# A change to a kernel

A Trainium2 kernel in raw Bass for eight cores. Each change is traced through the code before it is run; then its result is given, and at the end why.

## The inputs

From the reference program:

~~~python
kernel_name = 'mk_recurrent_d1_jaxref_1024_bcd5c4'
~~~

The reference program's inputs, by name, type and shape, before any split over the cores:

~~~text
L0_attn_x: float32 [2, 8192, 1024]
L0_attn_ln_w: float32 [1024]
L0_attn_ln_b: float32 [1024]
L0_attn_A_log: float32 [1024, 16]
L0_attn_B_mat: float32 [1024, 16]
L0_attn_C_mat: float32 [1024, 16]
L0_attn_D_vec: float32 [1024]
L0_attn_out_w: float32 [1024, 1024]
L0_attn_out_b: float32 [1024]
L0_attn_ln2_w: float32 [1024]
L0_attn_ln2_b: float32 [1024]
L0_attn_ffn1_w: float32 [4096, 1024]
L0_attn_ffn1_b: float32 [4096]
L0_attn_ffn2_w: float32 [1024, 4096]
L0_attn_ffn2_b: float32 [1024]
L0_ffn_Wr: float32 [1024, 8]
L0_ffn_rb: float32 [8]
L0_ffn_W1: float32 [8, 1024, 2048]
L0_ffn_W2: float32 [8, 2048, 1024]
L0_ffn_W3: float32 [8, 1024, 2048]
L0_ffn_Ws1: float32 [1024, 2048]
L0_ffn_Ws2: float32 [2048, 1024]
L0_ffn_Ws3: float32 [1024, 2048]
~~~

## The kernel

This version passes the check below. Parts that the changes do not touch are left out, as marked.

~~~python
import numpy as np
import contextlib
import concourse.bass as bass
import concourse.mybir as mybir
from concourse.bass_utils import run_bass_kernel_spmd
from concourse.bass_core_rust import IndirectOffsetOnAxis
F32 = mybir.dt.float32
I32 = mybir.dt.int32
AF = mybir.ActivationFunctionType
OP = mybir.AluOpType
AX = mybir.AxisListType
D = 1024
DG = 8
# ... lines 14 to 17 left out
TOWN = 2048
# ... lines 19 to 29 left out
ITEMS = [("S", g) for g in range(8)]
# ... lines 31 to 33 left out
NI = len(ITEMS)
NB_OF = [8 if k == "M" else 16 for k, _ in ITEMS]
NT_OF = [1 if k == "M" else 2 for k, _ in ITEMS]
FIRST = [sum(NB_OF[:i]) for i in range(NI + 1)]
NBLOCKS = FIRST[NI]
EVN = [sum(NT_OF[:i]) for i in range(NI + 1)]
LANDN = [[sum(1 for j in range(8, i) if NT_OF[j] > t) for i in range(NI + 1)] for t in range(2)]
SMALLN = [sum(n for n, (k, _) in zip(NB_OF[:i], ITEMS) if k == "M") for i in range(NI + 1)]
def transpose_order():
    for it in range(NI):
# ... lines 44 to 51 left out
def ap(handle, offset, pattern):
    return bass.AP(handle, offset, pattern)
def blocks_per_q(it):
    return NB_OF[it] // 4
def last_block(Q):
    it, q = divmod(Q, 4)
    return FIRST[it] + (q + 1) * blocks_per_q(it)
def last_unit(Q):
    return 2 * Q + 2
def unit_of(b):
    it = max(i for i in range(NI) if FIRST[i] <= b)
# ... lines 63 to 65 left out
def side_group(it, i):
    if it + 1 >= NI:
# ... lines 68 to 79 left out
class Chain:
    def __init__(self, sem):
        self.sem = sem
        self.n = 0
    def up(self):
        self.n += 1
        return self.sem
def build_program():
    nc = bass.Bass("TRN2", target_bir_lowering=False)
    def inp(name, shape):
        return nc.dram_tensor(name, shape, F32, kind="ExternalInput")
    dx = inp("x", [TOWN, D])
    dxp = inp("xp", [PRE, D])
    dxT = inp("xT", [D, PRE + TOWN])
# ... lines 94 to 113 left out
    dxn = nc.dram_tensor("xn_d", [TOWN, D], F32)
    drc = nc.dram_tensor("rc_d", [2, PRE + TOWN], F32)
    dsh = nc.dram_tensor("sh_d", [TOWN, D], F32)
    deo = nc.dram_tensor("eo_d", [EOROWS, D], F32)
    dyT = nc.dram_tensor("yT_d", [D, TOWN], F32)
    dxl = nc.dram_tensor("xl_d", [D, PRE + TOWN], F32)
    dout = nc.dram_tensor("out", [TOWN, D], F32, kind="ExternalOutput")
    with contextlib.ExitStack() as ES:
# ... lines 122 to 135 left out
        SC = sbuf("SC", 9216)
# ... lines 137 to 139 left out
        PW = {n: sbuf("P%d" % n, 128) for n in (384, 768, 1536, 3072)}
        Dsb, lnw_c, lnb_c, lnbm = sbuf("Dsb", 8), sbuf("lnw_c", 8), sbuf("lnb_c", 8), sbuf("lnbm", 24)
        ln2w_c, ln2b_c, ffn1b_c = sbuf("ln2w_c", 8), sbuf("ln2b_c", 8), sbuf("ffn1b_c", 32)
        rb_r, mask_r, wr = sbuf("rb_r", 8), sbuf("mask_r", 3), sbuf("wr", 64)
        epsc = sbuf("epsc", 1)
        mv, r1, sq, tv = sbuf("mv", 128), sbuf("r1", 64), sbuf("sq", 64), sbuf("tv", 64)
        nm, bnb = sbuf("nm", 2), sbuf("bnb", 24)
        RCc, RCt = sbuf("RCc", 128), sbuf("RCt", 128)
        LG, SE, M1, M2, MS = (sbuf(n, 128) for n in ("LG", "SE", "M1", "M2", "MS"))
        T1 = sbuf("T1", 128)
        mx, mn, SM = sbuf("mx", 32), sbuf("mn", 32), sbuf("SM", 160)
        WX, WS = sbuf("WX", 32), sbuf("WS", 16)
        PF, BL = sbuf("PF", 32), sbuf("BL", 32)
        PI, WT, TOK = sbuf("PI", 32, I32), sbuf("WT", 92, I32), sbuf("TOK", NBLK, I32)
        PS = ES.enter_context(nc.psum_tensor("PS", [128, 4096], F32))
        def bank(i, lo=0, n=512):
            return PS[:, i * 512 + lo:i * 512 + lo + n]
        def sem(name):
            return ES.enter_context(nc.semaphore(name))
        cst = sem("cst")
        wsA, wsB, wsC = ([sem("ws%s%d" % (c, i)) for i in range(2)] for c in "ABC")
        h_pe, o1_pe, o_pe, sl_r, g_r, t_pe, gt_r = (
            sem(n) for n in ("h_pe", "o1_pe", "o_pe", "sl_r", "g_r", "t_pe", "gt_r"))
# ... lines 163 to 169 stand in the diff
        px_ld, pst_r = [sem("px_ld%d" % i) for i in range(4)], sem("pst_r")
        rv_r, rs_r, rc_r, rct_r, rc_st = (sem(n) for n in ("rv_r", "rs_r", "rc_r", "rct_r", "rc_st"))
        lg_pe, lg_ev, rk_ev, m_r, rk_pe, oh_r, tk_pe, tok_r, wt_r = (
            sem(n) for n in ("lg_pe", "lg_ev", "rk_ev", "m_r", "rk_pe", "oh_r", "tk_pe", "tok_r", "wt_r"))
        wd_r, we_r = sem("wd_r"), sem("we_r")
        land = [sem("land0"), sem("land1")]
        nx_ld, nrc_ld = [sem("nx_ld%d" % i) for i in range(4)], [sem("nrc_ld%d" % i) for i in range(2)]
        nrm_p, nrm_c, nrm_st = sem("nrm_p"), sem("nrm_c"), [sem("nrm_st%d" % i) for i in range(4)]
        xp_ld, pf_done = sem("xp_ld"), sem("pf_done")
        ox_ld = [sem("ox_ld0"), sem("ox_ld1")]
        y_done, ys_r, yst = sem("y_done"), sem("ys_r"), [sem("yst0"), sem("yst1")]
        w1_ld, w2_ld, wo_ld = ([sem("w%s_ld%d" % (c, i)) for i in range(2)] for c in "12o")
        yt_ld, x1_ld, f2b_ld = sem("yt_ld"), [sem("x1_ld%d" % i) for i in range(4)], sem("f2b_ld")
        ob_ld = sem("ob_ld")
        op_pe, x1_r, var2_r, std2_r, xn1_r = (sem(n) for n in ("op_pe", "x1_r", "var2_r", "std2_r", "xn1_r"))
        t1_pe, t1_ev, f1_pe, gl_r, f2a_pe, f2_pe = (
            sem(n) for n in ("t1_pe", "t1_ev", "f1_pe", "gl_r", "f2a_pe", "f2_pe"))
        sf_r, tf3_r, tf4_r = sem("sf_r"), sem("tf3_r"), sem("tf4_r")
        x1b_r, s_ev, c21_r = sem("x1b_r"), sem("s_ev"), sem("c21_r")
        sh_ld, oi = [sem("sh_ld0"), sem("sh_ld1")], sem("oi")
        e1_ld, e2_ld = sem("e1_ld"), sem("e2_ld")
        cmb_r, gs_r, out_r, oc = sem("cmb_r"), sem("gs_r"), sem("out_r"), [sem("oc%d" % i) for i in range(4)]
        NCST = 16 * 15
        WA = [w * UNIT for w in range(2)]
        WB = [(2 + w) * UNIT for w in range(2)]
        WC = [(4 + w) * UNIT for w in range(2)]
        YT, XN1, SH, F2B = 0, 2048, 4096, 6144
        OWN, OWY = 7168, 8192
        NRC = 8192
        ydone_at, normed_at = {}, {}
        def own_x(k):
            ch, dg = divmod(k, DG)
# ... lines 202 to 207 stand in the diff
            for dst, src in ((triu, dtriu), (ones, dones), (ccol, dcol)):
                sp.dma_start(dst[:, :], src.ap()).then_inc(cst, 16)
            for dst, src, n in ((crow, drow, 246), (rb_r, drb, 8), (mask_r, dmask, 3)):
                sp.dma_start(dst[:, :], ap(src, 0, [[0, 128], [1, n]])).then_inc(cst, 16)
            for dst, src in ((Dsb, dD), (lnw_c, dlnw), (lnb_c, dlnb), (ln2w_c, dln2w), (ln2b_c, dln2b)):
                sp.dma_start(dst[:, :], ap(src, 0, [[1, 128], [128, DG]]),
                             allow_slow_non_contiguous=True).then_inc(cst, 16)
            sp.dma_start(ffn1b_c[:, :], ap(dffn1b, 0, [[1, 128], [128, 32]]),
                         allow_slow_non_contiguous=True).then_inc(cst, 16)
            for t in range(NPT):
                if t >= 4:
                    sp.wait_ge(pst_r, t - 3)
                else:
                    sp.wait_ge(cb_r, 1)
                    sp.wait_ge(asig_r, 1)
                o = (t % 4) * 1024
                sp.dma_start(SC[:, o:o + 1024], ap(dxp, t * 128 * D, [[D, 128], [1, D]])).then_inc(px_ld[t % 4], 16)
            def norm_x(c):
                if c >= 4:
                    sp.wait_ge(nrm_st[c % 4], 16 * (c // 4))
                x = (c % 4) * 2048
                sp.dma_start(SC[:, x:x + 2048],
                             ap(dxT, c * 256, [[PRE + TOWN, 128], [128 * (PRE + TOWN), DG], [1, 256]])
                             ).then_inc(nx_ld[c % 4], 16)
            def norm_rc(c):
                if c >= 2:
                    sp.wait_ge(nrm_p, c - 1)
                r = NRC + (c % 2) * 512
                sp.dma_start(SC[:, r:r + 512],
                             ap(drc, c * 256, [[0, 128], [PRE + TOWN, 2], [1, 256]])).then_inc(nrc_ld[c % 2], 16)
            def norm(lo, hi, rc_rows):
                for c in range(lo, lo + 4):
                    norm_x(c)
                sp.wait_ge(rc_st, rc_rows)
# ... lines 242 to 245 left out
                for k in range(4):
                    sp.wait_ge(nrm_st[k], 16 * ((hi - 1 - k) // 4 + 1))
            sp.wait_ge(pst_r, NPT)
            norm(0, 24, 32)
            for dg in range(DG):
                if dg > 0:
                    sp.wait_ge(pf_done, dg)
                sp.dma_start(SC[:, 0:PRE],
                             ap(dxl, dg * 128 * (PRE + TOWN), [[PRE + TOWN, 128], [1, PRE]])).then_inc(xp_ld, 16)
            sp.wait_ge(pf_done, DG)
            norm(24, 32, 64)
            for k in range(2):
                sp.dma_start(SC[:, OWN + k * 512:OWN + (k + 1) * 512], own_x(k)).then_inc(ox_ld[k], 16)
            for k in range(4):
                sp.dma_start(ap(dout, k * 512 * D, [[4 * D, 128], [1, 4 * D]]),
                             ap(dx, k * 512 * D, [[4 * D, 128], [1, 4 * D]])).then_inc(oi, 16)
            for G8 in range(8):
                for q in range(8):
                    QF = G8 * 8 + q
                    w = QF % 2
                    if QF < 2:
                        sp.wait_ge(h_pe, last_block(4 * NI - 2 + QF))
                        sp.dma_start(RING[:, WB[w]:WB[w] + UNIT],
                                     ap(doutw, w * 128 * UNIT, [[UNIT, 128], [1, UNIT]])).then_inc(wo_ld[w], 16)
                    else:
                        sp.wait_ge(f1_pe, (QF - 1) * 2)
                    sp.dma_start(RING[:, WA[w]:WA[w] + UNIT],
                                 ap(dffn1, q * 128 * UNIT, [[UNIT, 128], [1, UNIT]])).then_inc(w1_ld[w], 16)
                    if QF < 2:
                        sp.wait_ge(o_pe, last_unit(4 * NI - 2 + QF))
                    else:
                        sp.wait_ge(f2_pe, (QF - 1) * 2)
                    sp.dma_start(RING[:, WC[w]:WC[w] + UNIT],
                                 ap(dffn2, q * 128 * UNIT, [[UNIT, 128], [1, UNIT]])).then_inc(w2_ld[w], 16)
        def prog_pe(pe):
# ... lines 281 to 299 left out
            def side(it, i):
# ... lines 301 to 307 left out
                if p is not None:
# ... lines 309 to 311 left out
                    for t in range(2):
                        for kc in range(DG):
                            o = kc * 256 + t * 128
                            mm = pe.matmul(bank(7, t * 8, 8), XG[p % 2][:, o:o + 128], wr[:, kc * 8:kc * 8 + 8],
                                           start=(kc == 0), stop=(kc == DG - 1))
# ... lines 317 to 353 left out
            def small_out(it, i):
                Q = it * 4 + i // 2
                w = WC[Q % 2]
                n = SMALLN[it] + i + 1
                if i % 2 == 0:
                    pe.wait_ge(wsC[Q % 2], 16 * (Q // 2 + 1))
# ... lines 360 to 362 left out
                for hc in range(2):
                    for dh in range(2):
                        o = w + (i % 2 * 2 + hc) * 1024 + dh * 512
                        g = GT0 + (n % 2) * 256 + hc * 128
                        mm = pe.matmul(bank(dh), SG[:, g:g + 128], RING[:, o:o + 512],
# ... lines 368 to 378 left out
            def second_products(it, p):
                n = big_before(it) * 8 + p
                b = FIRST[it] + 2 * p
                Q = it * 4 + p // 2
                w = WC[Q % 2] + (p % 2) * 2048
                pe.wait_ge(wsC[Q % 2], 16 * (Q // 2 + 1))
# ... lines 385 to 405 left out
            for it in range(NI):
# ... lines 407 to 410 left out
                for i in range(NB_OF[it]):
                    b = FIRST[it] + i
                    Q = it * 4 + i // bq
                    if i % bq == 0:
                        pe.wait_ge(wsA[Q % 2], 16 * (Q // 2 + 1))
# ... lines 416 to 420 left out
                    for k13, base in ((0, WA[Q % 2]), (1, WB[Q % 2])):
                        if k13 == 1:
# ... lines 423 to 426 left out
                            if i % bq == 0:
                                pe.wait_ge(wsB[Q % 2], 16 * (Q // 2 + 1))
                        for kc in range(DG):
                            if small:
                                o = base + kc * 512 + (i % 2) * 256
                                mm = pe.matmul(bank(7, k13 * 256, 256), xg[:, kc * 256:kc * 256 + 128],
                                               RING[:, o:o + 256], start=(kc == 0), stop=(kc == DG - 1))
                            else:
                                o = base + kc * 512 + (i % 4) * 128
                                mm = pe.matmul(bank(7, k13 * 256, 256), RING[:, o:o + 128],
                                               xg[:, kc * 256:kc * 256 + 256], start=(kc == 0), stop=(kc == DG - 1))
                    mm.then_inc(h_pe, 1)
                    if i == 0:
                        if after_small:
                            small_out(it - 1, 7)
                        elif it > 0:
                            products(first_products(it - 1, 7), o1_pe, it, i)
                            products(second_products(it - 1, 7), o_pe, NI, 0)
                    elif small:
                        side(it, i)
                        small_out(it, i - 1)
                    elif i >= 2 and i % 2 == 0:
                        products(first_products(it, i // 2 - 1), o1_pe, it, i)
                    elif i >= 2:
                        products(second_products(it, i // 2 - 1), o_pe, it, i)
            products(first_products(NI - 1, 7), o1_pe, NI, 0)
            products(second_products(NI - 1, 7), o_pe, NI, 0)
            def outproj(g, t, dh, bk):
                if t == 0 and dh == 0:
                    pe.wait_ge(yt_ld, 16 * (g + 1))
                    if g == 0:
# ... lines 458 to 466 stand in the diff
            def x1_transposes(g, j, bk):
                pe.wait_ge(xn1_r, 2 * g + 2)
                for k in range(2):
                    for t in range(2):
                        o = XN1 + t * 1024 + (2 * j + k) * 128
# ... lines 472 to 478 stand in the diff
            def ffn_products(P, g, p):
                QF = P // 2
                q = P % 16
                pe.wait_ge(sf_r, P + 1)
                pe.wait_ge(tf3_r, P + 1)
                if q == 0 and P > 0:
                    pe.wait_ge(s_ev, P // 16)
                for k in range(3):
                    mm = pe.matmul(bank(4 + k), SS[:, k * 128:k * 128 + 128], TB[:, k * 512:k * 512 + 512],
                                   start=(q == 0), stop=(q == 15))
                mm.then_inc(f2a_pe, 1)
                if g is not None:
                    pe.wait_ge(gl_r, 2 * (g * 16 + p) + 2)
                    ffn_side(g, p)
                w = WC[QF % 2] + (P % 2) * 2048
                pe.wait_ge(w2_ld[QF % 2], 16 * (QF // 2 + 1))
                g1, g2 = G[(2 * P) % 4], G[(2 * P + 1) % 4]
                pe.matmul(bank(0), g1[:, 0:128], RING[:, w:w + 512], start=(q == 0), stop=(q == 15))
                pe.matmul(bank(1), g2[:, 0:128], RING[:, w + 1024:w + 1536], start=(q == 0), stop=(q == 15))
                o = 384 + (P % 2) * 128
                pe.matmul(bank(2), SS[:, o:o + 128], RING[:, w + 1536:w + 2048], start=(q == 0), stop=(q == 15))
                pe.wait_ge(tf4_r, P + 1)
                mm = pe.matmul(bank(3), g2[:, 128:256], TB[:, 1536:2048], start=(q == 0), stop=(q == 15))
                mm.then_inc(f2_pe, 1)
# ... lines 503 to 511 stand in the diff
                    QF = P // 2
                    if p % 2 == 0:
                        pe.wait_ge(w1_ld[QF % 2], 16 * (QF // 2 + 1))
                    if p == 0:
# ... lines 516 to 522 stand in the diff
                    for k in range(2):
                        for kc in range(DG):
                            o = WA[QF % 2] + kc * 512 + ((2 * p + k) % 4) * 128
# ... lines 526 to 531 stand in the diff
        def prog_dve(v):
            dc = Chain(dv)
            def bc(t, off, w, dims):
                return ap(t, off, [[w, 128]] + dims)
            def tile_stats(buf, o, base, col, sem_):
                v.bn_stats(bnb[:, base:base + 6], buf[:, o:o + 512]).then_inc(dc.up(), 1)
                v.bn_stats(bnb[:, base + 6:base + 12], buf[:, o + 512:o + 1024]).then_inc(dc.up(), 1)
                v.wait_ge(dv, dc.n)
                v.bn_aggr(mv[:, 2 * col:2 * col + 2], bnb[:, base:base + 12]).then_inc(sem_, 1)
            def pair_stats(p):
                v.wait_ge(xo_ld[p % 2], 32 * (p // 2 + 1))
                for t in range(2):
                    tile_stats(LAND, ((p % 2) * 2 + t) * 1024, 12 * t, NPT + 2 * p + t, var_r)
            def pair_norm(p):
                c = NPT + 2 * p
                v.wait_ge(std_r, p + 1)
                v.reciprocal(r1[:, c:c + 2], sq[:, c:c + 2]).then_inc(dc.up(), 1)
                v.wait_ge(var_r, 2 * p + 2)
                v.wait_ge(dv, dc.n)
                v.scalar_tensor_tensor(nm[:, :], bc(mv, 2 * c, 128, [[2, 2]]), -1.0, r1[:, c:c + 2],
                                       OP.mult, OP.mult).then_inc(dc.up(), 1)
                v.wait_ge(dv, dc.n)
                for t in range(2):
                    o = ((p % 2) * 2 + t) * 1024
# ... lines 556 to 559 left out
            def scan_constants():
# ... lines 561 to 563 left out
                v.tensor_tensor(CB[:, :], SC[:, 128:256], SC[:, 256:384], OP.mult).then_inc(cb_r, 1)
                v.wait_ge(asig_r, 1)
# ... lines 566 to 580 left out
            def pre_stats(t):
                v.wait_ge(px_ld[t % 4], 16 * (t // 4 + 1))
                tile_stats(SC, (t % 4) * 1024, 12 * (t % 2), t, pst_r)
# ... lines 584 to 588 left out
            def rc_cols(lo, hi, dst):
                n = hi - lo
                v.reciprocal(tv[:, lo:hi], sq[:, lo:hi]).then_inc(dc.up(), 1)
# ... lines 592 to 596 left out
            def scan_steps():
                def norm_piece(c):
                    x3 = bc(SC, (c % 4) * 2048, 9216, [[256, DG], [1, 256]])
# ... lines 600 to 602 left out
                    v.tensor_tensor(x3, x3, bc(SC, r, 9216, [[0, DG], [1, 256]]), OP.mult).then_inc(dc.up(), 1)
                    v.wait_ge(dv, dc.n)
                    v.tensor_tensor(x3, x3, bc(SC, r + 256, 9216, [[0, DG], [1, 256]]), OP.add).then_inc(nrm_p, 1)
# ... lines 606 to 612 left out
                for dg in range(DG):
# ... lines 614 to 616 left out
                    for n in range(NST):
                        l = dg * NST + n
                        T = 6144
                        lo, hi = SC[:, 0:3072], SC[:, 3072:6144]
                        for m in (3072, 1536, 768, 384):
                            if m == 3072:
                                yield 3.4
                                if n == 0:
                                    v.wait_ge(xp_ld, 16 * (dg + 1))
# ... lines 626 to 629 left out
                            v.scalar_tensor_tensor(SC[:, T:T + m], lo, PW[m][:, l:l + 1], hi,
                                                   OP.mult, OP.add).then_inc(dc.up(), 1)
                            v.wait_ge(dv, dc.n)
                            lo, hi = SC[:, T:T + m // 2], SC[:, T + m // 2:T + m]
                        v.tensor_tensor_scan(SC[:, T + 384:T + 768], bc(Asig, l, 128, [[0, 384]]), SC[:, T:T + 384],
# ... lines 635 to 637 left out
                        v.tensor_copy(H0[:, l:l + 1], SC[:, T + 767:T + 768]).then_inc(pf_done if last else dc.up(), 1)
                        if last:
                            v.wait_ge(pf_done, dg + 1)
# ... lines 641 to 652 left out
                for k in range(4 * DG):
                    dg = k % DG
                    x = SC[:, OWN + (k % 2) * 512:OWN + (k % 2) * 512 + 512]
                    y = SC[:, OWY + (k % 2) * 512:OWY + (k % 2) * 512 + 512]
# ... lines 657 to 660 left out
                    v.tensor_scalar(y, x, Dsb[:, dg:dg + 1], None, OP.mult).then_inc(dc.up(), 1)
                    v.wait_ge(dv, dc.n)
                    for n in range(NST):
                        l = dg * NST + n
# ... lines 665 to 881 left out
            for it in range(NI):
                small = ITEMS[it][0] == "M"
                for i in range(NB_OF[it]):
# ... lines 885 to 911 left out
                    if it == 2:
                        if i == 11:
                            v.wait_ge(rs_r, 1)
                            v.reciprocal(r1[:, 0:NPT], sq[:, 0:NPT]).then_inc(dc.up(), 1)
# ... lines 916 to 962 left out
            item_out(NI - 1)
            def x1_half(g, t, dh, bk):
                j = (g % 2) * 2 + t
                o = j * 1024 + dh * 512
                if dh == 0:
                    v.wait_ge(x1_ld[j], 16 * (g // 2 + 1))
                    if g == 0 and t == 0:
                        v.wait_ge(ob_ld, 16)
                v.tensor_tensor(LAND[:, o:o + 512], LAND[:, o:o + 512], SG[:, dh * 512:dh * 512 + 512],
                                OP.add).then_inc(dc.up(), 1)
                v.wait_ge(dv, dc.n)
                v.wait_ge(op_pe, 4 * g + 2 * t + dh + 1)
                v.tensor_tensor(LAND[:, o:o + 512], LAND[:, o:o + 512], bank(bk), OP.add).then_inc(x1_r, 1)
                if dh == 1:
                    v.wait_ge(x1_r, 4 * g + 2 * t + 2)
                    tile_stats(LAND, j * 1024, 12 * t, t, var2_r)
            def x1_norm(g):
                v.wait_ge(std2_r, g + 1)
                v.reciprocal(r1[:, 0:2], sq[:, 0:2]).then_inc(dc.up(), 1)
# ... lines 982 to 988 left out
                for t in range(2):
                    o = ((g % 2) * 2 + t) * 1024
                    v.tensor_scalar(SC[:, XN1 + t * 1024:XN1 + (t + 1) * 1024], LAND[:, o:o + 1024],
                                    r1[:, t:t + 1], nm[:, t:t + 1], OP.mult, OP.add).then_inc(xn1_r, 1)
                v.wait_ge(xn1_r, 2 * g + 2)
                if g == 0:
                    v.wait_ge(f2b_ld, 16)
                for t in range(2):
                    o = ((g % 2) * 2 + t) * 1024
                    v.tensor_tensor(LAND[:, o:o + 1024], LAND[:, o:o + 1024], SC[:, F2B:F2B + 1024],
                                    OP.add).then_inc(x1b_r, 1)
            def combine(g, t):
                tl = 2 * g + t
                o = SH + t * 1024
                v.wait_ge(sh_ld[t], 16 * (g + 1))
                v.wait_ge(e1_ld, 16 * (tl + 1))
                v.scalar_tensor_tensor(SC[:, o:o + 1024], EV[:, 0:1024], WX[:, tl:tl + 1], SC[:, o:o + 1024],
                                       OP.mult, OP.add).then_inc(dc.up(), 1)
                v.wait_ge(dv, dc.n)
                v.wait_ge(e2_ld, 16 * (tl + 1))
                v.scalar_tensor_tensor(SC[:, o:o + 1024], EV[:, 1024:2048], WX[:, NT + tl:NT + tl + 1],
                                       SC[:, o:o + 1024], OP.mult, OP.add).then_inc(cmb_r, 1)
            def group_out(g):
                v.wait_ge(f2_pe, 16 * (g + 1))
                if g < 7:
                    v.wait_ge(t1_pe, 4 * (g + 2))
                q = [SC[:, XN1 + k * 512:XN1 + k * 512 + 512] for k in range(4)]
                quarters(q[0], q[1], q[2], q[3], c21_r, s_ev)
                v.wait_ge(c21_r, g + 1)
                v.wait_ge(s_ev, g + 1)
            def finish(g):
                v.wait_ge(x1b_r, 2 * g + 2)
                v.wait_ge(gs_r, 2 * g + 2)
                for t in range(2):
                    o = ((g % 2) * 2 + t) * 1024
                    x = LAND[:, o:o + 1024]
                    v.tensor_tensor(x, x, SC[:, XN1 + t * 1024:XN1 + (t + 1) * 1024], OP.add).then_inc(dc.up(), 1)
                    v.wait_ge(dv, dc.n)
                    v.tensor_tensor(x, x, SC[:, SH + t * 1024:SH + (t + 1) * 1024], OP.mult).then_inc(out_r, 1)
            for t in range(2):
# ... lines 1029 to 1034 stand in the diff
                    P = g * 16 + p
                    v.wait_ge(gl_r, 2 * P + 2)
                    if P == 0:
                        v.wait_ge(o1_pe, npair)
                        v.wait_ge(o_pe, 8 * NI)
                    else:
                        v.wait_ge(f2a_pe, P)
                        if P > 1:
                            v.wait_ge(f2_pe, P - 1)
                    sums(2 * P, P, sf_r)
                    if g > 0 and p == 0:
# ... lines 1046 to 1052 stand in the diff
                    if p == 11:
                        combine(g, 0)
                    if p == 14:
                        combine(g, 1)
                    scan_some(8.0, NBLOCKS + P)
            group_out(7)
            finish(7)
        def prog_act(s):
            def load_pair(p):
                if p >= 2:
                    s.wait_ge(tr_pe, TR[("x", p - 2, 1, 1)])
                    s.wait_ge(xn_st, 32 * (p - 1))
                for t in range(2):
                    o = ((p % 2) * 2 + t) * 1024
                    s.dma_start(LAND[:, o:o + 1024],
                                ap(dx, (2 * p + t) * 128 * D, [[D, 128], [1, D]])).then_inc(xo_ld[p % 2], 16)
            def store_pair(p):
                for t in range(2):
                    o = ((p % 2) * 2 + t) * 1024
                    s.wait_ge(xn_r, 2 * p + t + 1)
                    s.dma_start(ap(dxn, (2 * p + t) * 128 * D, [[D, 128], [1, D]]),
                                LAND[:, o:o + 1024]).then_inc(xn_st, 16)
            def pair_sqrt(p):
                c = NPT + 2 * p
                s.wait_ge(var_r, 2 * p + 2)
                s.activation(sq[:, c:c + 2], ap(mv, 2 * c + 1, [[128, 128], [2, 2]]), AF.Sqrt,
                             bias=epsc[:, 0:1]).then_inc(std_r, 1)
# ... lines 1080 to 1102 left out
                        dst = ap(deo, (SMALL0 + sl * 128) * D, [[D, 128], [1, D]])
                    s.dma_start(dst, EV[:, t * 1024:(t + 1) * 1024]).then_inc(ev_st[t], 16)
            def norm_out(c):
                x = (c % 4) * 2048
                s.wait_ge(nrm_p, c + 1)
                for dg in range(DG):
                    o = x + dg * 256
                    bias = lnbm[:, (c // 8) * 8 + dg:(c // 8) * 8 + dg + 1] if c < 24 else lnb_c[:, dg:dg + 1]
                    s.activation(SC[:, o:o + 256], SC[:, o:o + 256], AF.Identity, bias=bias,
                                 scale=lnw_c[:, dg:dg + 1]).then_inc(nrm_c, 1)
                s.wait_ge(nrm_c, 8 * (c + 1))
                s.dma_start(ap(dxl, c * 256, [[PRE + TOWN, 128], [128 * (PRE + TOWN), DG], [1, 256]]),
                            SC[:, x:x + 2048]).then_inc(nrm_st[c % 4], 16)
            def scan_out(k):
                ch, dg = divmod(k, DG)
                y = SC[:, OWY + (k % 2) * 512:OWY + (k % 2) * 512 + 512]
                s.wait_ge(y_done, k + 1)
                if k + 2 < 4 * DG:
                    s.dma_start(SC[:, OWN + (k % 2) * 512:OWN + (k % 2) * 512 + 512],
                                own_x(k + 2)).then_inc(ox_ld[k % 2], 16)
                s.activation(y, y, AF.Silu).then_inc(ys_r, 1)
                s.wait_ge(ys_r, k + 1)
                s.dma_start(ap(dyT, dg * 128 * TOWN + ch * 512, [[TOWN, 128], [1, 512]]), y).then_inc(yst[k % 2], 16)
# ... lines 1126 to 1131 stand in the diff
                for hf in range(2):
                    evict_group(("x", 0, t, hf), 2 * t + hf)
            for it in range(NI):
                small = ITEMS[it][0] == "M"
                after_small = it > 0 and ITEMS[it - 1][0] == "M"
                for i in range(NB_OF[it]):
                    b = FIRST[it] + i
                    if (small and i > 0) or (after_small and i == 0):
                        im, jm = (it, i - 1) if small and i > 0 else (it - 1, 7)
                        n = SMALLN[im] + jm + 1
                        s.wait_ge(t_pe, n)
                        if n > 2:
                            s.wait_ge(o_pe, im * 8 + jm - 1 if jm >= 2 else (im - 3) * 8 + 7 + jm)
                        o = GT0 + (n % 2) * 256
                        s.activation(SG[:, o:o + 256], bank(5, 0, 256), AF.Copy).then_inc(gt_r, 1)
                    s.wait_ge(h_pe, b + 1)
                    if b >= 2:
                        s.wait_ge(g_r, b - 1)
                    s.activation(SL[b % 2], bank(7, 256, 256), AF.Silu).then_inc(sl_r, 1)
                    if i == 0 and it > 0:
                        evict_item(it - 1)
                        if ITEMS[it - 1][0] == "M":
                            store_item(it - 1)
# ... lines 1155 to 1166 left out
                    if side_rc(it, i) is not None:
# ... lines 1168 to 1174 left out
                        s.dma_start(ap(drc, o + PRE + TOWN, [[128, n], [1, 128]]),
# ... lines 1176 to 1184 left out
                    if (it, i) == (0, 6):
                        s.wait_ge(cst, NCST)
                        s.activation(Asig[:, :], SC[:, 0:128], AF.Sigmoid).then_inc(asig_r, 1)
                    if it == 2:
                        if i == 10:
                            s.wait_ge(pst_r, NPT)
                            s.activation(sq[:, 0:NPT], ap(mv, 1, [[128, 128], [2, NPT]]), AF.Sqrt,
                                         bias=epsc[:, 0:1]).then_inc(rs_r, 1)
                        if i == 12:
                            s.wait_ge(rv_r, 1)
                            s.activation(sq[:, 0:NPT], tv[:, 0:NPT], AF.Sqrt, bias=epsc[:, 0:1]).then_inc(rs_r, 1)
                    if (it, i) == (8, 1):
                        s.wait_ge(rv_r, 2)
                        s.activation(sq[:, NPT:64], tv[:, NPT:64], AF.Sqrt, bias=epsc[:, 0:1]).then_inc(rs_r, 1)
                    if (it, i) == (8, 5):
                        s.wait_ge(wd_r, 1)
                        s.activation(WX[:, :], WX[:, :], AF.Exp).then_inc(we_r, 1)
                    for c in normed_at.get(b - 1, []):
                        norm_out(c)
                    for k in ydone_at.get(b - 1, []):
                        scan_out(k)
            for k in ydone_at.get(NBLOCKS - 1, []):
                scan_out(k)
            store_item(NI - 1)
            def x1_sqrt(g):
                s.wait_ge(var2_r, 2 * g + 2)
                s.activation(sq[:, 0:2], ap(mv, 1, [[128, 128], [2, 2]]), AF.Sqrt,
                             bias=epsc[:, 0:1]).then_inc(std2_r, 1)
            def x1_evict(g, j, bk):
                s.wait_ge(t1_pe, 4 * g + j + 1)
                if j == 0 and g > 1:
                    s.wait_ge(f1_pe, 16 * (g - 1))
                for k in range(2):
                    dg = 2 * j + k
                    s.activation(XG[g % 2][:, dg * 256:dg * 256 + 256], bank(bk, k * 256, 256), AF.Identity,
# ... lines 1220 to 1226 stand in the diff
                    s.wait_ge(f1_pe, P + 1)
                    if P >= 2:
                        s.wait_ge(f2_pe, P - 1)
                    else:
                        s.wait_ge(o_pe, 8 * NI)
                    for k in range(2):
                        f = 2 * p + k
                        s.activation(G[f % 4][:, :], bank(7, k * 256, 256), AF.Gelu,
                                     bias=ffn1b_c[:, f:f + 1]).then_inc(gl_r, 1)
                    for k in ydone_at.get(NBLOCKS + P - 1, []) if P > 0 else []:
                        scan_out(k)
                    if g < 7 and p == 10:
                        x1_sqrt(g + 1)
                    if g < 7 and p >= 12:
                        x1_evict(g + 1, p - 12, 7)
                    if p == 15:
                        for t in range(2):
                            o = SH + t * 1024
                            s.wait_ge(cmb_r, 2 * g + t + 1)
                            s.activation(SC[:, o:o + 1024], SC[:, o:o + 1024], AF.Silu).then_inc(gs_r, 1)
        def prog_pool(g):
            pc = Chain(po)
            g.memset(epsc[:, :], EPS).then_inc(eps_r, 1)
# ... lines 1250 to 1267 left out
                                OP.subtract).then_inc(done, 1)
            def pair_sums(Q, k):
                it = Q // 4
                if ITEMS[it][0] == "M":
                    return
                p = (Q % 4) * 2 + k
                n = big_before(it) * 8 + p
                w = WC[Q % 2] + k * 2048
                g.wait_ge(wsC[Q % 2], 16 * (Q // 2 + 1))
                if n > 0:
                    g.wait_ge(o1_pe, n)
                sums3(w, t3_r)
                if n > 0:
                    jt, jp = (it, p - 1) if p else ([j for j in range(it) if ITEMS[j][0] != "M"][-1], 7)
                    g.wait_ge(o_pe, jt * 8 + jp + 1)
                g.wait_ge(t3_r, n + 1)
                sum4(w, t4_r)
            for it in range(NI):
                kind, sl = ITEMS[it]
                if it == 8:
                    g.wait_ge(wt_r, 1)
                for q in range(4):
                    Q = it * 4 + q
# ... lines 1291 to 1296 stand in the diff
                    unit(WB[w], dWs3, dW3, it, q, wsB[w])
                    if Q >= 1:
                        pair_sums(Q - 1, 0)
                    if Q >= 2:
                        g.wait_ge(o_pe, last_unit(Q - 2))
                    unit(WC[w], dWs2, dW2, it, q, wsC[w])
                    if Q >= 1:
                        pair_sums(Q - 1, 1)
                    if it >= 7 and it + 1 < NI and q == (3 if it == 7 else 2):
                        nk, nsl = ITEMS[it + 1]
                        if it == 7:
                            g.wait_ge(tok_r, 1)
                            g.wait_ge(xn_st, 16 * NT)
                        for t in range(NT_OF[it + 1]):
                            prev = [j for j in range(8, it + 1) if NT_OF[j] > t]
                            if prev:
                                g.wait_ge(tr_pe, TR[("x", prev[-1], t, 1)])
                            c = 2 * nsl + t if nk == "B" else 2 * NBIG + nsl
# ... lines 1315 to 1333 stand in the diff
                    if k >= 2:
                        g.wait_ge(oc[j], 16 * (k // 2))
                    g.dma_start(LAND[:, j * 1024:(j + 1) * 1024], rows(dxn, 2 * k + t)).then_inc(x1_ld[j], 16)
            def store_out(k):
                for t in range(2):
                    j = (k % 2) * 2 + t
                    g.wait_ge(out_r, 2 * k + t + 1)
                    g.dma_start(rows(dout, 2 * k + t), LAND[:, j * 1024:(j + 1) * 1024],
                                accum_op=OP.add).then_inc(oc[j], 16)
            def expert_rows(tl):
                if tl > 0:
                    g.wait_ge(cmb_r, tl)
                else:
                    for tt in range(2):
                        g.wait_ge(ev_st[tt], 16 * sum(1 for n in NT_OF if n > tt))
                for kk, e_ld in ((0, e1_ld), (1, e2_ld)):
                    g.indirect_dma_start(EV[:, kk * 1024:(kk + 1) * 1024], None, ap(deo, 0, [[D, EOROWS], [1, D]]),
# ... lines 1351 to 1356 stand in the diff
            g.wait_ge(o_pe, 8 * NI)
            g.dma_start(SG[:, :], ap(doutb, 0, [[0, 128], [1, D]])).then_inc(ob_ld, 16)
            for k in range(8):
                for p in range(16):
                    P = k * 16 + p
                    QF = P // 2
                    w = WC[QF % 2] + (P % 2) * 2048
                    g.wait_ge(w2_ld[QF % 2], 16 * (QF // 2 + 1))
                    if P > 0:
                        g.wait_ge(f2a_pe, P)
                    sums3(w, tf3_r)
                    if P > 0:
                        g.wait_ge(f2_pe, P)
                    g.wait_ge(tf3_r, P + 1)
                    sum4(w, tf4_r)
# ... lines 1372 to 1379 stand in the diff
                        expert_rows(2 * k)
                    if p == 12:
                        expert_rows(2 * k + 1)
            store_out(7)
            for j in range(4):
                g.wait_ge(oc[j], 16 * 4)
        block = ES.enter_context(nc.Block())
        block.sync(prog_sync)
        block.tensor(prog_pe)
        block.vector(prog_dve)
        block.scalar(prog_act)
        block.gpsimd(prog_pool)
    return nc
def kernel(**inputs):
    f = np.float32
    def arr(name):
        return np.asarray(inputs[name], dtype=f)
    x = np.ascontiguousarray(arr("L0_attn_x"))
    B, S, _ = x.shape
    per = S // 4
    def in_units(w):
        i, o = w.shape
        return np.ascontiguousarray(w.reshape(i // 128, 128, o // 512, 512).transpose(2, 1, 0, 3)).reshape(-1, UNIT)
# ... lines 1403 to 1458 left out
~~~

## The check

Each version is built for the chip and then run in the instruction-level simulator with its race detector on. The run must end, and the outputs must be finite and agree with the reference within bounds. A version can fail by a data race, a semaphore race, a deadlock, NaN or inf, wrong values, a read of memory that it has not written, or a refusal by the build. The simulator fills memory that was never written with NaN and refuses most reads of bytes that still belong to an earlier tile. The race detector takes semaphore waits and drains, with what follows from them, as order. Queue order serves between TensorE's matmuls and transposes, except in the row-tile case below; on another engine it does not order a compute instruction's write after an earlier compute instruction's read, whatever the distance. It also counts as data races, when nothing orders them, two engines on one PSUM bank and 32-partition quadrant, reads included; two matmuls from different row tiles of one tiling mode into one bank and quadrant; and two Pool instructions in which different Q7 cores both read or both write the same 16 partitions, the cores being counted from each operand's start partition. A wait on an engine's compute instruction covers its earlier compute instructions. Most reads of SBUF or PSUM bytes last written under another tensor's name are refused, padding included.

## Change 1, to the kernel above

~~~diff
--- before.py
+++ after.py
@@ -163,7 +163,7 @@
         s_r, t3_r, t4_r, p6_r = sem("s_r"), sem("t3_r"), sem("t4_r"), sem("p6_r")
         ev_r, ev_st = sem("ev_r"), [sem("ev_st0"), sem("ev_st1")]
         tr_pe, tr_ev = sem("tr_pe"), sem("tr_ev")
-        cb_r, eps_r, asig_r = sem("cb_r"), sem("eps_r"), sem("asig_r")
+        cb_r, eps_r, asig_r, sq0_r = sem("cb_r"), sem("eps_r"), sem("asig_r"), sem("sq0_r")
         dv, po = sem("dv"), sem("po")
         id_ld, wr_ld, xo_ld = sem("id_ld"), sem("wr_ld"), [sem("xo_ld0"), sem("xo_ld1")]
         var_r, std_r, xn_r, xn_st = sem("var_r"), sem("std_r"), sem("xn_r"), sem("xn_st")
@@ -202,6 +202,7 @@
             return ap(dxl, dg * 128 * (PRE + TOWN) + PRE + ch * 512, [[PRE + TOWN, 128], [1, 512]])
         def prog_sync(sp):
             sp.dma_start(ident[:, :], dident.ap()).then_inc(id_ld, 16)
+            sp.wait_ge(xo_ld[0], 32)
             sp.dma_start(wr[:, :], ap(dWr, 0, [[NEXP, 128], [NEXP * 128, DG], [1, NEXP]])).then_inc(wr_ld, 16)
             for dst, src in ((SC[:, 0:128], dAlog), (SC[:, 128:256], dB), (SC[:, 256:384], dC)):
                 sp.dma_start(dst, ap(src, 0, [[NST, 128], [NST * 128, DG], [1, NST]])).then_inc(cst, 16)
@@ -458,9 +459,10 @@
                         for w in range(2):
                             pe.wait_ge(wo_ld[w], 16)
                         pe.wait_ge(ev_r, EVN[NI])
+                yt = SH if g == 1 else YT
                 for dg in range(DG):
                     o = WB[dg // 4] + (dg % 4) * 1024 + dh * 512
-                    y = YT + dg * 256 + t * 128
+                    y = yt + dg * 256 + t * 128
                     mm = pe.matmul(bank(bk), SC[:, y:y + 128], RING[:, o:o + 512],
                                    start=(dg == 0), stop=(dg == DG - 1))
                 mm.then_inc(op_pe, 1)
@@ -472,7 +474,7 @@
                         mm = pe.transpose(bank(bk, k * 256 + t * 128, 128), SC[:, o:o + 128], ident[:, :])
                 mm.then_inc(t1_pe, 1)
             def ffn_side(g, p):
-                if g < 7 and 6 <= p < 10:
+                if 1 <= g < 7 and 6 <= p < 10:
                     outproj(g + 1, (p - 6) // 2, p % 2, 7)
                 if g < 7 and p >= 12:
                     x1_transposes(g + 1, p - 12, 7)
@@ -503,9 +505,14 @@
             for t in range(2):
                 for dh in range(2):
                     outproj(0, t, dh, t * 2 + dh)
+            outproj(1, 0, 0, 4)
+            outproj(1, 0, 1, 5)
+            for j in range(4):
+                x1_transposes(0, j, j)
+            outproj(1, 1, 0, 6)
+            pe.wait_ge(t1_ev, 2)
+            outproj(1, 1, 1, 0)
             pe.wait_ge(g_r, NBLOCKS)
-            for j in range(4):
-                x1_transposes(0, j, 4 + j)
             for g in range(8):
                 for p in range(16):
                     P = g * 16 + p
@@ -516,7 +523,7 @@
                         pe.wait_ge(t1_ev, 8 * (g + 1))
                     if P >= 1:
                         pe.wait_ge(gl_r, 2 * P)
-                    if g < 7 and 7 <= p < 11:
+                    if 1 <= g < 7 and 7 <= p < 11:
                         pe.wait_ge(x1_r, 4 * (g + 1) + p - 6)
                     if g < 7 and p >= 13:
                         pe.wait_ge(t1_ev, 8 * (g + 1) + 2 * (p - 12))
@@ -526,6 +533,8 @@
                             mm = pe.matmul(bank(7, k * 256, 256), RING[:, o:o + 128],
                                            XG[g % 2][:, kc * 256:kc * 256 + 256], start=(kc == 0), stop=(kc == DG - 1))
                     mm.then_inc(f1_pe, 1)
+                    if P == 1:
+                        pe.wait_ge(x1_r, 8)
                     if P >= 1:
                         ffn_products(P - 1, g, p)
             ffn_products(127, None, 0)
@@ -1029,6 +1038,9 @@
                 for dh in range(2):
                     x1_half(0, t, dh, t * 2 + dh)
             x1_norm(0)
+            for t in range(2):
+                for dh in range(2):
+                    x1_half(1, t, dh, (4, 5, 6, 0)[t * 2 + dh])
             npair = big_before(NI) * 8
             for g in range(8):
                 for p in range(16):
@@ -1046,7 +1058,7 @@
                         group_out(g - 1)
                     if g > 0 and p == 1:
                         finish(g - 1)
-                    if g < 7 and 6 <= p < 10:
+                    if 1 <= g < 7 and 6 <= p < 10:
                         x1_half(g + 1, (p - 6) // 2, p % 2, 7)
                     if g < 7 and p == 10:
                         x1_norm(g + 1)
@@ -1126,6 +1138,8 @@
             load_pair(0)
             load_pair(1)
             s.wait_ge(eps_r, 1)
+            s.activation(sq[:, 0:1], epsc[:, :], AF.Sqrt).then_inc(sq0_r, 1)
+            s.wait_ge(sq0_r, 1)
             pair_sqrt(0)
             store_pair(0)
             for t in range(2):
@@ -1220,7 +1234,7 @@
                                  bias=ln2b_c[:, dg:dg + 1], scale=ln2w_c[:, dg:dg + 1]).then_inc(t1_ev, 1)
             x1_sqrt(0)
             for j in range(4):
-                x1_evict(0, j, 4 + j)
+                x1_evict(0, j, j)
             for g in range(8):
                 for p in range(16):
                     P = g * 16 + p
@@ -1291,6 +1305,8 @@
                     w = Q % 2
                     if Q >= 2:
                         g.wait_ge(h_pe, last_block(Q - 2))
+                    if Q == 0:
+                        g.wait_ge(xo_ld[0], 32)
                     unit(WA[w], dWs1, dW1, it, q, wsA[w])
                     if Q == 0:
                         g.wait_ge(var_r, 1)
@@ -1315,19 +1331,18 @@
                             g.indirect_dma_start(LAND[:, t * 1024:(t + 1) * 1024], None,
                                                  ap(dxn, 0, [[D, TOWN], [1, D]]),
                                                  IndirectOffsetOnAxis(ap=TOK[:, c:c + 1], axis=0)).then_inc(land[t], 16)
-            pair_sums(4 * NI - 1, 0)
-            pair_sums(4 * NI - 1, 1)
             def rows(t_, tile):
                 return ap(t_, tile * 128 * D, [[D, 128], [1, D]])
             def early_loads(k):
                 for i in range(2):
                     g.wait_ge(yst[i], 16 * 4 * (k // 2 + 1))
-                if k == 0:
+                if k < 2:
                     g.wait_ge(tr_pe, len(TR))
                     g.wait_ge(tk_pe, 1)
                 else:
                     g.wait_ge(op_pe, 4 * k)
-                g.dma_start(SC[:, YT:YT + 2048],
+                yt = SH if k == 1 else YT
+                g.dma_start(SC[:, yt:yt + 2048],
                             ap(dyT, k * 256, [[TOWN, 128], [128 * TOWN, DG], [1, 256]])).then_inc(yt_ld, 16)
                 for t in range(2):
                     j = (k % 2) * 2 + t
@@ -1351,6 +1366,9 @@
                                          IndirectOffsetOnAxis(ap=PI[:, kk * NT + tl:kk * NT + tl + 1], axis=0)
                                          ).then_inc(e_ld, 16)
             early_loads(0)
+            early_loads(1)
+            pair_sums(4 * NI - 1, 0)
+            pair_sums(4 * NI - 1, 1)
             g.wait_ge(oi, 16 * 4)
             g.dma_start(SC[:, F2B:F2B + 1024], ap(dffn2b, 0, [[0, 128], [1, D]])).then_inc(f2b_ld, 16)
             g.wait_ge(g_r, NBLOCKS)
@@ -1372,8 +1390,10 @@
                     if k > 0 and p == 3:
                         store_out(k - 1)
                     if p == 4:
-                        if k < 7:
+                        if 1 <= k < 7:
                             early_loads(k + 1)
+                        if k == 0:
+                            g.wait_ge(op_pe, 8)
                         for t in range(2):
                             g.dma_start(SC[:, SH + t * 1024:SH + (t + 1) * 1024], rows(dsh, 2 * k + t)).then_inc(sh_ld[t], 16)
                     if p == 5:
~~~

### Trace

1. The hunks in diff order.
 - New semaphore `sq0_r`.
 - SP waits `xo_ld[0]` 32 before loading `wr`.
 - `outproj` for g=1 reads SC at SH (4096) instead of YT (0).
 - `ffn_side` does outproj(g+1) only for g>=1.
 - PE prologue: outproj(1) into banks 4, 5, 6, 0; the transposes of g=0 into banks 0-3; the `g_r` wait moves after them.
 - PE loop: the `x1_r` wait applies for 1<=g; a new `x1_r` 8 wait at P==1.
 - DVE: x1_half(1) from banks 4, 5, 6, 0 right after x1_norm(0), and none in g=0.
 - ACT: a dummy Sqrt into `sq[:, 0:1]`; x1_evict(0) from banks 0-3.
 - Pool: an `xo_ld[0]` wait at Q==0; the last `pair_sums` move after the early loads; `early_loads(1)` directly follows `early_loads(0)` and targets SH and LAND 2048..4095; at k=0, p=4 a wait `op_pe` 8 precedes the SH load.

2. Can the `xo_ld[0]` waits hang, or be met by other increments? ACT's `load_pair(0)` issues two DMAs of 16 each and waits on nothing, since p<2. The next user of `xo_ld[0]` is load_pair(2), behind `tr_pe` of pair 0, whose data comes from those first two DMAs. So 32 means exactly those two. Pool's `epsc` memset is ahead of its new wait.

3. The dummy Sqrt reads `epsc` after `eps_r` 1 and writes `sq[:, 0:1]`. `s.wait_ge(sq0_r, 1)` orders it before ACT's later `sq[:, 0:NPT]` write. Its form is a plain SBUF activation, legal on ACT.

4. Is SH free when early_loads(1) writes it? SC 4096..6143 was norm slot c%4=2. SP's `nrm_st` waits precede its `ox_ld` loads; DVE's scan steps, `y_done`, ACT's store and `yst` 64 follow, and Pool waits `yst` 64 for k=1 (k//2+1 = 1, chunk 0). The chain orders norm before the write. The own-scan scratch is in left-out lines. SH's second write, `sh_ld` at k=0, waits `op_pe` 8, the count after outproj(1,1,1), so all SH reads by PE are past.

5. LAND 2048..4095 for x1_ld[2] and x1_ld[3]: `tr_pe` len(TR) covers the transposes, and Pool's earlier `xn_st` 16*NT covers the stores out of it. For k=1 no `oc` wait is needed.

6. PSUM by hand. outproj(0) fills banks 0-3, op_pe 1..4. outproj(1,0,*) fills banks 4 and 5, op_pe 5 and 6. The transposes wait `xn1_r` 2, which DVE raises after reading banks 0-3. outproj(1,1,0) goes to bank 6, op_pe 7. `t1_ev` 2 means ACT's two evictions for j=0 out of bank 0 are done; then outproj(1,1,1) takes bank 0, op_pe 8. DVE reads (4,5,6,0) at op_pe 5, 6, 7, 8, matching 4g+2t+dh+1. FFN products first touch banks 4-6 and 0-3 at P=1, behind `x1_r` 8 and `t1_ev` 8. Bank 7 at P=0 is behind `g_r` NBLOCKS. Earlier readers of banks 4 and 5 are guarded by `ev_r` EVN[NI] in outproj(0); where DVE raises that last count is in left-out lines.

7. mv, bnb and sq reuse: x1_half(1) rewrites mv columns 0..3. ACT's read of them for g=0 is before `std2_r` 1, which DVE waited for; DVE's own read for `nm` lies before the `xn1_r` wait. ACT's x1_sqrt(1) waits `var2_r` 4, raised after DVE read `sq`. These hold.

8. Could moving the last pair_sums deadlock? PE's products for the last item need Pool's sums, and Pool now waits first for `yst` 64. Scan chunk 0 must then finish before roughly block 14 of the last item. The scan starts around item 8, while `ydone_at` is computed in left-out lines. The printed lines show no cycle.

9. Does `yt_ld` still identify its load? Both calls end in `.then_inc(yt_ld, 16)`. PE waits `pe.wait_ge(yt_ld, 16 * (g + 1))`: 16 for g=0, 32 for g=1. Before the change, early_loads(1) waited `op_pe` 4, which PE reaches only after its wait at 16; so a second increment could not arrive while that wait was open. Now k=1 takes the branch `if k < 2:` with `tr_pe` and `tk_pe`, both already satisfied by k=0, and the same `yst` 64. Between the two DMAs Pool only issues x1 loads; nothing waits for `yt_ld`, `x1_ld` or `op_pe`.

10. So two DMAs are in flight on one semaphore, one writing SC 0..2047, the other SC 4096..6143. The Trainium skill's DMA page, on why a DMA increments its semaphore by 16, states that two in-flight DMAs sharing a semaphore can satisfy a wait before the first has fully landed. Their issue on the same Pool queue does not help: that page also says that DMAs through one engine or queue are not ordered in completion. PE's wait at 16 can be met by the SH load, and outproj(0) then reads YT before its bytes are in.

11. Does another PE wait close this? outproj(0) also waits `wo_ld` and `ev_r`. `ev_r` comes from evicting the last item, and Pool's last sums follow the issue of both loads, but issue is not completion; neither wait observes YT landing. The wait at 32 for g=1 comes only after outproj(0)'s matmuls. The other loads keep a semaphore per slot (`x1_ld[j]`, `sh_ld[t]`), which limits the fault to `yt_ld`.

12. Weighing: banks, SH reuse and LAND reuse hold on the printed lines. The unordered pair of `yt_ld` increments is present on every schedule as a missing order, although a lucky run would still give right values. The forecast is a semaphore race at PE's wait for `yt_ld` 16, with the implied unordered read of YT behind it.

Verdict before the run: it fails with a semaphore race (chance of passing: 12 in 100).

### Result

The version failed with a semaphore race.

~~~text
SemaphoreRace: PE (I-12256) waits for semaphore $186 yt_ld >= 16, which can be met by Pool (I-32560) (incremented it to 16) and also by Pool (I-32567) (incremented it to 32): on hardware the wait may pass after either.
~~~

## Trying a fix

Steps 9 and 10 found it: I-32560 and I-32567 are the `dyT` loads of `early_loads(0)` and `early_loads(1)`, raising `yt_ld` to 16 and 32, and I-12256 is PE's wait in `outproj(0, 0, 0, 0)`. Each buffer needs its own count, selected by group parity.

~~~diff
--- before.py
+++ after.py
@@ -180,5 +180,6 @@
         y_done, ys_r, yst = sem("y_done"), sem("ys_r"), [sem("yst0"), sem("yst1")]
         w1_ld, w2_ld, wo_ld = ([sem("w%s_ld%d" % (c, i)) for i in range(2)] for c in "12o")
-        yt_ld, x1_ld, f2b_ld = sem("yt_ld"), [sem("x1_ld%d" % i) for i in range(4)], sem("f2b_ld")
+        yt_ld = [sem("yt_ld%d" % i) for i in range(2)]
+        x1_ld, f2b_ld = [sem("x1_ld%d" % i) for i in range(4)], sem("f2b_ld")
         ob_ld = sem("ob_ld")
         op_pe, x1_r, var2_r, std2_r, xn1_r = (sem(n) for n in ("op_pe", "x1_r", "var2_r", "std2_r", "xn1_r"))
@@ -455,5 +456,5 @@
             def outproj(g, t, dh, bk):
                 if t == 0 and dh == 0:
-                    pe.wait_ge(yt_ld, 16 * (g + 1))
+                    pe.wait_ge(yt_ld[g % 2], 16 * (g // 2 + 1))
                     if g == 0:
                         for w in range(2):
@@ -1344,5 +1345,5 @@
                 yt = SH if k == 1 else YT
                 g.dma_start(SC[:, yt:yt + 2048],
-                            ap(dyT, k * 256, [[TOWN, 128], [128 * TOWN, DG], [1, 256]])).then_inc(yt_ld, 16)
+                            ap(dyT, k * 256, [[TOWN, 128], [128 * TOWN, DG], [1, 256]])).then_inc(yt_ld[k % 2], 16)
                 for t in range(2):
                     j = (k % 2) * 2 + t
~~~

Groups 0 and 1 now raise separate semaphores to 16. Load 2 follows `op_pe` 8 and load 3 follows `op_pe` 12, so each reuse of a semaphore comes after PE's previous wait on it. One more semaphore is needed; number 186 leaves room below 256. A hidden second fault could lie in the scan scratch near SH or in the moved last `pair_sums`, but the printed orders hold, so a pass is likely. Chance of passing: 82 in 100.

The patched version passed the check.

The pass confirms that counting the two Y loads apart ends the semaphore race, and that the rest of the change passes with it; the patched version was not run on a chip. It cures the fault, adds no wait and gives up no overlap. "Each buffer needs its own count" is inexact: from group 2 on both parities load YT, so the count belongs to a load in flight. The printed lines show no other place to mend.

## Why change 1 failed

The rule is that an increment which a wait does not count, but which could meet it in place of one that it counts, must be ordered after that wait, or after the increments that the wait counts. The second `yt_ld` load had neither order. The Trainium skill's DMA page gives the hazard of two DMAs in flight on one semaphore, and the message names the wait and the two loads. Before the change, `op_pe` 4, raised by PE in outproj(0) behind its first Y wait, held the second load back. A chip could be harmed: outproj(0) could read YT early.

The trace in hindsight. The forecast was right. Steps 9 and 10 decided it, and they hold; step 11 rightly found no other PE wait that observes the load. Step 8's start of the scan around item 8 is not shown on the printed lines. The counts stand: `op_pe` runs 1 to 8 over outproj(0) and outproj(1), and banks 4, 5, 6, 0 match in PE and DVE. The pass of the patched version, which keeps the same bank plan, SH load and moved `pair_sums`, settles for the checker the doubts of steps 4, 6 and 8, which rested on left-out lines (own-scan scratch, the last `ev_r`, `ydone_at`). A run in which YT is really read early is not shown.

To carry over. When a load is hoisted next to an earlier one on the same semaphore, check whether the dropped wait was what kept the second increment behind the consumer's first wait; if so, order the second load after that wait or after the first load's completion, or give the two loads separate semaphores, which keeps both in flight.
